# A change to a kernel

A Trainium2 kernel in raw Bass. Each change is traced through the code before it is run; then its result is given, and at the end why.

## The inputs

From the reference program:

~~~python
kernel_name = 'mk_adj_resnorm_d2_adj_r2_4769e9'
~~~

The reference program's inputs, by name, type and shape:

~~~text
x: float32 [32, 256, 128]
adj: int32 [32, 256, 256]
L0_gnn_W: float32 [128, 128]
L0_gnn_b: float32 [128]
L0_gnn_a: float32 [64, 1]
L1_gnn_W1: float32 [64, 128]
L1_gnn_b1: float32 [64]
L1_gnn_g1: float32 [64]
L1_gnn_be1: float32 [64]
L1_gnn_W2: float32 [1, 64]
L1_gnn_b2: float32 [1]
L1_gnn_Wg: float32 [128, 128]
L1_gnn_bg: float32 [128]
L1_gnn_gg: float32 [128]
L1_gnn_beg: float32 [128]
L1_gnn_Wt: float32 [128, 256]
L1_gnn_bt: float32 [128]
~~~

## The kernel

This version passes the check below. Parts that the changes do not touch are left out, as marked.

~~~python
from contextlib import ExitStack
import concourse.bass as bass
from concourse import mybir
ALU = mybir.AluOpType
ACT = mybir.ActivationFunctionType
AX = mybir.AxisListType
F32 = mybir.dt.float32
I32 = mybir.dt.int32
P = 128
EPS = 1e-5
MASKED = -float(2 ** 53)
ABS_BITS = 0x7FFFFFFF
def gnn_pair_kernel(nc, x, adj, W0, b0, a0, W1, b1, g1, be1, W2, b2, Wg, bg, gg, beg, Wt, bt, out):
    B, N, C = x.shape
    O = W1.shape[0]
    DH = a0.shape[0] // 2
    H = C // DH
    NT = N // P
    TILES = B * NT
    HALF = N // 2
    RING = N + HALF
    GI = 16
    CH = GI * HALF
    BANK = 512
    CHUNKS = N // GI
    PAIRS = CHUNKS // 2
    ND = 4
    HC = CH // 2
    NREC = B * PAIRS * 4
    SUMS, SQUARES = B * 192, B * 192 + B * PAIRS
    WIN = 2 * (PAIRS - 1)
    assert N == 2 * P and C == P and 2 * O == P and CHUNKS == 16 and HC == 2 * BANK
    scratch = nc.dram_tensor("ring_scores", (B, N * HALF), F32)
    kept = nc.dram_tensor("kept_h", (B, PAIRS, P, HC), F32)
    with ExitStack() as ctx:
# ... lines 36 to 39 left out
        def sem(name):
            return ctx.enter_context(nc.semaphore(name))
        rows = sb("rows", [P, TILES, C])
        ring = sb("ring", [P, B * RING])
        yt = sb("yt", [P, B * N])
        diff = sb("diff", [P, ND, CH])
        hcopy = sb("hcopy", [P, 4, HC])
        habs = sb("habs", [P, 4, HC])
        ident = sb("ident", [P, P])
        w1t = sb("w1t", [P, O])
        w0v = sb("w0v", [P, C + H])
        wgt = sb("wgt", [P, P])
        wtt = sb("wtt", [P, 2, P])
        par = sb("par", [P, 64])
# ... lines 54 to 56 left out
        adjt = sb("adjt", [P, 2, NT * N], I32)
# ... lines 58 to 62 left out
        btb = sb("btb", [P, C])
        small = sb("small", [P, 64])
        em = [ring[:, q * 2048:(q + 1) * 2048] for q in range(2)]
        ex = [ring[:, 4096 + q * 2048:4096 + (q + 1) * 2048] for q in range(2)]
        pt = ring[:, 8192:8192 + NT * H * N].rearrange("p (t h n) -> p t h n", t=NT, h=H)
# ... lines 68 to 75 stand in the diff
        ablk, b0col, b0b = diff[:, 2, 768:776], diff[:, 2, 776:777], diff[:, 2, 896:1024]
        biasrow = diff[:, 2, 1024:1024 + C + H]
        wraw = diff[:, 3, 0:512].rearrange("p (k n) -> p k n", k=4)
        l0s = [diff[:, 3, 512 + q * 64:576 + q * 64].rearrange("p (k t h) -> p k t h", k=8, t=NT) for q in range(2)]
        sring = sb("sring", [P, BANK])
        prob = sb("prob", [P, NT, N])
        probt = sb("probt", [P, NT, N])
        agg = sb("agg", [P, NT, C])
        aggt = sb("aggt", [P, N])
        keptb = diff[:, 2:4, :].rearrange("p a (b n) -> p (a b) n", b=2)
        ys = [diff[:, q, 0:512] for q in range(2)]
        yz = [diff[:, q, 512:1024] for q in range(2)]
        xs = [diff[:, q, 1024:1536] for q in range(2)]
        onorm = [diff[:, 2 + q, 0:512] for q in range(2)]
        ps = [pb(f"ps{i}", [P, 2 * BANK]) for i in range(4)]
        ejp = ps[0][:, :].rearrange("p (h n) -> p h n", h=H)
        xtp = ps[1][:, 0:256]
        hp = ps[1][:, 0:NT * (C + H)].rearrange("p (t n) -> p t n", t=NT)
# ... lines 94 to 101 stand in the diff
        agp = ps[3][:, BANK:BANK + 256]
        yp = ps[3][:, BANK + 256:2 * BANK]
        w_loaded = sem("w_loaded")
        ident_zero = sem("ident_zero")
        ident_done = sem("ident_done")
# ... lines 107 to 119 left out
        mask_ready = sem("mask_ready")
        xit_ready = sem("xit_ready")
        xit_copied = sem("xit_copied")
        ej_ready = sem("ej_ready")
# ... lines 124 to 126 left out
        em_ready = sem("em_ready")
        mj_ready = sem("mj_ready")
        l0_small = sem("l0_small")
        bias_ready = sem("bias_ready")
        exp_done = sem("exp_done")
        pmax_done = sem("pmax_done")
        pt_ready = sem("pt_ready")
        pt_copied = sem("pt_copied")
# ... lines 135 to 140 stand in the diff
        ln_small = sem("ln_small")
        ln_var = sem("ln_var")
        ln_sqrt = sem("ln_sqrt")
        ln_ready = sem("ln_ready")
        ln_row = sem("ln_row")
# ... lines 146 to 150 left out
        h_ready = sem("h_ready")
        even_done = sem("even_done")
        st_sum = sem("st_sum")
        odd_done = sem("odd_done")
# ... lines 155 to 167 left out
        b_h = sem("b_h")
        b_copy = sem("b_copy")
        b_kept = sem("b_kept")
        sr_ready = sem("sr_ready")
# ... lines 172 to 210 left out
        def pair_windows(b, j):
            k, tp = j // 2, j % 2
            base = b * RING + 2 * HALF // 2 * tp + 8 * k
            step = HALF // 2
            xj = ring_ap(base + 1, [[step, 2], [1, 8], [1, HALF]])
            xi_ = ring_ap(base, [[step, 2], [1, 8], [0, HALF]])
            return xj, xi_
        def chunk4(buf):
# ... lines 219 to 221 left out
        def _(sp):
            rows_in = x.rearrange("b n c -> (b n) c").rearrange("(t p) c -> p t c", p=P)
            def load_l0(b, q):
                if not isinstance(b, int) or b >= 2:
                    sp.wait_ge(xit_ready, b - 1)
                    sp.wait_ge(em_ready, 2 * b - 2)
# ... lines 228 to 235 left out
            with sp.Fori(2, B - 1, 2) as b:
                load_l0(b, 0)
                load_l0(b + 1, 1)
            def keep(b, k):
                sp.wait_ge(kept_copied, b * PAIRS + k + 1)
                sp.dma_start(kept[b, k, :, :], hcopy[:, k % 4, :]).then_inc(kept_stored[k % 4], 16)
            with sp.Fori(0, B) as b:
                for k in range(PAIRS):
                    keep(b, k)
            for q in range(4):
                sp.wait_ge(kept_stored[q], 16 * B * PAIRS // 4)
            sp.wait_ge(params_ready, 1)
            def load_kept(b, k, free):
                if not free:
                    sp.wait_ge(sr_ready, b * PAIRS + k - 3)
# ... lines 251 to 256 left out
            def store_scores(b):
                sp.wait_ge(sr_copied, b + 1)
                for t in range(4):
                    sp.dma_start(scratch[b, t * (N // 4) * HALF:(t + 1) * (N // 4) * HALF].rearrange("(p n) -> p n", p=16),
                                 sring[32 * t:32 * t + 16, :]).then_inc(sr_stored, 16)
            def load_blocks(b, first):
# ... lines 263 to 267 left out
                base = b * (N * HALF)
                for n, (off, width) in enumerate([(0, P - 1), (P - 1, P), (P * (HALF - 1) + N - 1, P),
                                                  (P * (HALF - 1) + P - 1, P)]):
                    dst = ub[:, n, P - width:P]
                    sp.dma_start(dst, bass.AP(scratch, base + off, [[HALF - 1, P], [1, width]])).then_inc(u_loaded, 16)
            def graph(b, lead=False, first=False):
                for k in range(PAIRS):
                    load_kept(b, k, lead and k < 4)
                    if not lead:
                        if k == 3:
                            load_adj2(b - 1, first)
                        if k == 4:
                            store_scores(b - 1)
                        if k == 6:
                            load_blocks(b - 1, first)
            graph(0, lead=True)
            graph(1, first=True)
            with sp.Fori(2, B) as b:
                graph(b)
# ... lines 287 to 293 left out
            with sp.Fori(0, TILES // 4 - 1, 2) as g:
# ... lines 295 to 299 left out
        def _(pool):
            nc.gpsimd.memset(ident[:, :], 0.0).then_inc(ident_zero, 1)
            pool.wait_ge(ident_zero, 1)
            nc.gpsimd.affine_select(out=ident[:, :], in_=ident[:, :], compare_op=ALU.not_equal, fill=1.0, base=0,
                                    pattern=[[-1, P]], channel_multiplier=1).then_inc(ident_done, 1)
            nc.gpsimd.memset(band[:, :, :], 1.0).then_inc(band_one, 1)
            pool.wait_ge(band_one, 1)
            for n, (base, cm, step) in enumerate([(-1, -1, 1), (0, 1, -1), (-1, 1, -1), (-1, -1, 1)]):
                last = nc.gpsimd.affine_select(out=band[:, n, :], in_=band[:, n, :], compare_op=ALU.is_ge, fill=0.0,
# ... lines 309 to 314 stand in the diff
            with pool.Fori(0, TILES // 4 - 1, 2) as g:
                keep_rows(g, 0)
                keep_rows(g + 1, 1)
            def mask_blocks(b):
                pool.wait_ge(u_loaded, 64 * (b + 1))
                nc.gpsimd.tensor_tensor(ub[:, :, :], ub[:, :, :], band[:, :, :], ALU.mult).then_inc(u_masked, 1)
            with pool.Fori(0, B) as b:
                mask_blocks(b)
            def x_part(g, q):
                if not isinstance(g, int) or g >= 2:
                    pool.wait_ge(o_ready, g - 1)
                nc.gpsimd.tensor_copy(xs[q].rearrange("p (b n) -> p b n", b=2),
                                      ring_ap(g * 2 * RING, [[RING, 2], [1, N]])).then_inc(xs_ready, 1)
            pool.wait_ge(y_copied, B)
            pool.wait_ge(b_h, B * PAIRS)
            x_part(0, 0)
            x_part(1, 1)
            with pool.Fori(2, TILES // 4 - 1, 2) as g:
# ... lines 333 to 335 left out
        def _(act):
            act.dma_start(w0raw, W0).then_inc(w_loaded, 16)
            act.dma_start(wraw[0:O, 0, :], W1).then_inc(w_loaded, 16)
# ... lines 339 to 341 left out
            for h in range(H):
                act.dma_start(ablk[DH * h:DH * (h + 1), h:h + 1], a0[0:DH, :]).then_inc(a_loaded, 16)
                act.dma_start(ablk[DH * h:DH * (h + 1), H + h:H + h + 1], a0[DH:2 * DH, :]).then_inc(a_loaded, 16)
# ... lines 345 to 347 left out
            for col, v in enumerate([b1, g1, be1]):
                for half in range(2):
                    act.dma_start(par[half * O:(half + 1) * O, col:col + 1],
                                  v.rearrange("(n a) -> n a", a=1)).then_inc(par_loaded, 16)
            for half in range(2):
                act.dma_start(par[half * O:(half + 1) * O, 3:4], W2.rearrange("a n -> n a")).then_inc(par_loaded, 16)
            act.dma_start(par[:, 4:5], b2.rearrange("(a n) -> a n", a=1).to_broadcast([P, 1])).then_inc(par_loaded, 16)
            for col, v in ((5, bg), (6, gg), (7, beg)):
                act.dma_start(par[:, col:col + 1], v.rearrange("(n a) -> n a", a=1)).then_inc(par_loaded, 16)
            def transposed_x(b, q):
                act.wait_ge(xit_ready, b + 1)
                nc.scalar.activation(xit[q], xtp, ACT.Copy).then_inc(xit_copied, 1)
            def exps(b, q, first=False):
# ... lines 361 to 363 left out
                for t in range(NT):
                    for h in range(H):
                        c = slice(t * 1024 + h * N, t * 1024 + (h + 1) * N)
                        nc.scalar.activation(ex[q][:, c], em[q][:, c], ACT.Exp, bias=l0s[q][:, 4, t, h:h + 1])
                        last = nc.scalar.activation(em[q][:, c], em[q][:, c], ACT.Exp, scale=0.2,
                                                    bias=l0s[q][:, 5, t, h:h + 1])
                    last.then_inc(exp_done, 1)
            def copy_weights(b, first=False):
                for t in range(NT):
                    act.wait_ge(pt_ready, 2 * b + t + 1)
                    if not first:
                        act.wait_ge(out_ready, b)
# ... lines 376 to 398 stand in the diff
                act.wait_ge(ln_tr, g + 1)
                src = ps[q][:, 0:BANK].rearrange("p (b n) -> p b n", b=2)
                nc.scalar.activation(ring_ap(g * 2 * RING, [[RING, 2], [1, N]]), src, ACT.Copy)
                nc.scalar.activation(ring_ap(g * 2 * RING + N, [[RING, 2], [1, HALF]]), src[:, :, 0:HALF],
                                     ACT.Copy).then_inc(ln_copied, 1)
            with act.Fori(0, TILES // 4 - 1, 2) as g:
                to_ring(g, 0)
                to_ring(g + 1, 1)
            def absolute(n, j):
                act.wait_ge(sub_done, n + 1)
                nc.scalar.activation(diff[:, j % ND, :], diff[:, j % ND, :], ACT.Abs).then_inc(abs_done, 1)
            def odd_sums(b, k, first=False):
                act.wait_ge(h_ready, b * CHUNKS + 2 * k + 2)
                if not (first and k < 4):
# ... lines 413 to 421 stand in the diff
                    for j in (2 * k + 2, 2 * k + 3):
                        absolute(b * CHUNKS + j, j)
                    odd_sums(b, k, first)
            absolute(0, 0)
            absolute(1, 1)
            graph_sums(0, first=True)
            with act.Fori(1, B) as b:
                graph_sums(b)
            act.wait_ge(even_done, B * PAIRS)
            means = bass.AP(yt, 1, [[B * N, P], [3, NREC]])
            m2 = bass.AP(yt, 2, [[B * N, P], [3, NREC]])
            junk = habs[:, 0, 0:NREC]
            act.wait_ge(odd_done, B * PAIRS)
            nc.scalar.activation(junk, m2, ACT.Copy, accum_out=par[:, 16:17]).then_inc(st_act, 1)
            act.wait_ge(st_small, 2)
            act.wait_ge(st_act, 1)
            nc.scalar.activation(junk, means, ACT.Square, bias=par[:, 18:19], accum_out=par[:, 19:20]).then_inc(st_act, 1)
            act.wait_ge(st_small, 14)
            nc.scalar.activation(par[:, 36:37], par[:, 35:36], ACT.Sqrt).then_inc(st_act, 1)
            act.wait_ge(st_small, 18)
            nc.scalar.activation(par[:, 41:42], par[:, 39:40], ACT.Abs).then_inc(st_act, 1)
            act.wait_ge(params_ready, 1)
            for q in range(4):
                act.wait_ge(kept_stored[q], 16 * B * PAIRS // 4)
            def evacuate(b, k, lead=False):
                n = b * PAIRS + k
                act.wait_ge(b_h, n + 1)
                if not (lead and k < 2):
                    act.wait_ge(sr_ready, n - 1)
# ... lines 451 to 456 stand in the diff
            def take_scores(b, first):
                act.wait_ge(sr_ready, PAIRS * (b + 1))
                if not first:
                    act.wait_ge(sr_stored, 64 * b)
                nc.scalar.activation(sring[:, :], srp, ACT.Copy).then_inc(sr_copied, 1)
            def exponentials(b):
                act.wait_ge(sc_max, b + 1)
                for t in range(NT):
                    last = nc.scalar.activation(prob[:, t, :], prob[:, t, :], ACT.Exp, bias=small[:, 2 + t:3 + t],
                                                accum_out=small[:, 4 + t:5 + t])
                last.then_inc(prob_ready, 1)
            def probs_out(b):
                act.wait_ge(probt_ready, b + 1)
                nc.scalar.activation(probt[:, :, :], ppt.rearrange("p (t n) -> p t n", t=NT), ACT.Copy).then_inc(probt_copied, 1)
            def aggt_out(b):
                act.wait_ge(aggt_ready, b + 1)
                nc.scalar.activation(aggt[:, :], agp, ACT.Copy).then_inc(aggt_copied, 1)
            def y_out(b):
# ... lines 475 to 483 stand in the diff
                        if k == 6:
                            exponentials(b - 1)
                        if k == 7:
                            probs_out(b - 1)
                        if k == 2 and not first:
# ... lines 489 to 498 stand in the diff
            exponentials(B - 1)
            probs_out(B - 1)
            aggt_out(B - 1)
            y_out(B - 1)
# ... lines 503 to 505 left out
            def norm_y(g, q, first=False):
                if not first:
                    act.wait_ge(ys_ready, g - 1)
                nc.scalar.activation(yz[q], bass.AP(yt, g * BANK, [[B * N, P], [1, BANK]]), ACT.Identity,
                                     scale=small[:, 12:13], bias=small[:, 13:14]).then_inc(ys_z, 1)
            norm_y(0, 0, True)
            norm_y(1, 1, True)
            with act.Fori(2, TILES // 4 - 1, 2) as g:
# ... lines 514 to 518 left out
        def _(pe):
            pe.wait_ge(ident_done, 1)
            pe.wait_ge(w_loaded, 64)
            tw = ps[0]
            nc.tensor.transpose(tw[:, 0:P], w0raw, ident[:, :])
            nc.tensor.transpose(tw[:, P:P + O], wraw[0:O, 0, :], ident[0:O, 0:O])
            nc.tensor.transpose(tw[:, 2 * P:3 * P], wraw[:, 1, :], ident[:, :])
            nc.tensor.transpose(tw[:, 3 * P:4 * P], wraw[:, 2, :], ident[:, :])
            nc.tensor.transpose(tw[:, 4 * P:5 * P], wraw[:, 3, :], ident[:, :]).then_inc(wt_ready, 1)
            pe.wait_ge(w_copied, 1)
            pe.wait_ge(a_loaded, 16 * (2 * H + 1))
            nc.tensor.matmul(ps[1][:, 0:2 * H], w0tr, ablk, start=True, stop=True).then_inc(v_ready, 1)
            pe.wait_ge(cb_copied, 1)
            nc.tensor.matmul(ps[1][:, 512:512 + H], vjb[:, 0, :], ablk[:, 0:H], start=True, stop=False)
            nc.tensor.matmul(ps[1][:, 512:512 + H], vjb[:, 0, :], ablk[:, H:2 * H], start=False, stop=True).then_inc(cb_ready, 1)
            pe.wait_ge(v_copied, 1)
            def front(b, q, first=False):
                pe.wait_ge(xi_loaded[q], 8 * (b - q) + 16)
                if not first:
                    pe.wait_ge(ei_ready, b)
                for t in range(NT):
                    last = nc.tensor.transpose(xtp[:, t * P:(t + 1) * P], xi[q][:, t, :], ident[:, :])
                last.then_inc(xit_ready, 1)
                pe.wait_ge(xit_copied, b + 1)
                for t in range(NT):
                    last = nc.tensor.matmul(hp[:, t, :], xit[q][:, t * P:(t + 1) * P], w0v[:, :], start=True, stop=True)
                last.then_inc(hp_ready, 1)
                if not first:
                    pe.wait_ge(em_ready, 2 * b)
                for h in range(H):
                    last = nc.tensor.matmul(ejp[:, h, :], vjb[:, h, :], xit[q], start=True, stop=True)
                last.then_inc(ej_ready, 1)
            def transpose_weights(b, q, first=False):
                for t in range(NT):
                    pe.wait_ge(pmax_done, 2 * b + t + 1)
                    if not first:
                        pe.wait_ge(pt_copied, 2 * b + t - 1)
                    for jt in range(NT):
                        for h in range(H):
                            c = t * 1024 + h * N + jt * P
                            last = nc.tensor.transpose(ptp[t][:, jt * 512 + h * P:jt * 512 + (h + 1) * P],
                                                       ex[q][:, c:c + P], ident[:, :])
                    last.then_inc(pt_ready, 1)
            def weighted_sums(b, q, first=False):
# ... lines 563 to 566 left out
                else:
                    pe.wait_ge(row_ready, b)
                for dst, values in ((outp, True), (denp, False)):
                    for jt in range(NT):
                        for h in range(H):
                            w = hval[q][:, jt, h * DH:(h + 1) * DH] if values else ones
                            last = nc.tensor.matmul(dst[h * DH:(h + 1) * DH, :], w, pt[:, jt, h, :],
# ... lines 574 to 597 stand in the diff
            weighted_sums(B - 2, 0)
            sums_to_rows(B - 2)
            transpose_weights(B - 1, 1)
            weighted_sums(B - 1, 1)
            sums_to_rows(B - 1)
            def transpose_rows(g, q, first=False):
# ... lines 604 to 606 left out
                for t in range(4):
                    last = nc.tensor.transpose(ps[q][:, t * P:(t + 1) * P], onorm[q][:, t * P:(t + 1) * P], ident[:, :])
                last.then_inc(ln_tr, 1)
            transpose_rows(0, 0, True)
            transpose_rows(1, 1, True)
            with pe.Fori(2, TILES // 4 - 1, 2) as g:
# ... lines 613 to 630 stand in the diff
                for j in range(CHUNKS):
                    stat_chunk(b, j)
            for j in range(2):
                stat_chunk(B, j)
            pe.wait_ge(st_small, 3)
            nc.tensor.matmul(ps[2][:, 0:1], diag[:, :], par[:, 17:18], start=True, stop=True).then_inc(st_pe, 1)
            pe.wait_ge(st_small, 10)
            nc.tensor.matmul(ps[2][:, 512:514], diag[:, :], par[:, 28:30], start=True, stop=True).then_inc(st_pe, 1)
            pe.wait_ge(st_small, 21)
            nc.tensor.matmul(ps[2][:, 0:2], agg[0:O, 0, :], par[0:O, 42:44], start=True, stop=True).then_inc(st_pe, 1)
            pe.wait_ge(params_ready, 1)
            def score_products(k):
                for w in (wlin, wabs):
                    for t in range(4):
                        if w is wabs:
                            src = habs[:, 2 * (k % 2) + t // 2, :]
                        else:
                            src = keptb[:, k % 4, :] if t // 2 else hcopy[:, k % 2, :]
                        last = nc.tensor.matmul(srp[32 * t:32 * t + 32, :], w[:, WIN - 2 * k:WIN - 2 * k + 32],
                                                src[:, (t % 2) * BANK:(t % 2 + 1) * BANK],
                                                start=(k == 0 and w is wlin), stop=(k == PAIRS - 1 and w is wabs),
                                                skip_group_check=True)
                last.then_inc(sr_ready, 1)
            def pair(b, k, lead=False):
                n = b * PAIRS + k
# ... lines 656 to 662 stand in the diff
                    if k == 1 and not lead:
                        pe.wait_ge(sr_copied, b)
                    score_products((k - 1) % PAIRS)
            def scores(b):
                pe.wait_ge(u_masked, b + 1)
                nc.tensor.matmul(scp[:, 0:256], ident[:, :], ub[:, 0:2, :], start=True, stop=False, skip_group_check=True)
                nc.tensor.matmul(scp[:, 256:512], ident[:, :], ub[:, 2:4, :], start=False, stop=False, skip_group_check=True)
                for n, m in enumerate((0, 2, 1, 3)):
                    nc.tensor.matmul(scp[:, n * P:(n + 1) * P], ub[:, m, :], ident[:, :], start=False, stop=False,
                                     skip_group_check=True)
                for n in (0, 3):
                    last = nc.tensor.matmul(scp[:, n * P:(n + 1) * P], ident[:, :], diag[:, :], start=False, stop=(n == 3),
                                            skip_group_check=True)
                last.then_inc(sc_ready, 1)
            def transpose_probs(b):
                pe.wait_ge(prob_ready, b + 1)
                for t in range(NT):
                    for jt in range(NT):
                        last = nc.tensor.transpose(ppt[:, jt * N + t * P:jt * N + (t + 1) * P],
                                                   prob[:, t, jt * P:(jt + 1) * P], ident[:, :])
# ... lines 683 to 691 left out
            def transpose_agg(b):
                pe.wait_ge(agg_copied, b + 1)
                for t in range(NT):
                    last = nc.tensor.transpose(agp[:, t * P:(t + 1) * P], agg[:, t, :], ident[:, :])
# ... lines 696 to 699 left out
            def graph(b, lead=False, first=False):
                for k in range(PAIRS):
                    pair(b, k, lead)
                    if not lead:
                        if k == 5:
                            scores(b - 1)
                        if k == 7:
                            transpose_probs(b - 1)
                        if k == 0 and not first:
                            aggregate(b - 2)
                        if k == 2 and not first:
                            transpose_agg(b - 2)
                        if k == 3 and not first:
                            second_projection(b - 2)
            graph(0, lead=True)
            graph(1, first=True)
            with pe.Fori(2, B) as b:
                graph(b)
            pe.wait_ge(b_copy, B * PAIRS)
            pe.wait_ge(b_kept, B * PAIRS)
            score_products(PAIRS - 1)
# ... lines 721 to 728 left out
            def output(g, q, first=False):
# ... lines 730 to 733 left out
                for t in range(4):
                    nc.tensor.matmul(ps[q][:, t * C:(t + 1) * C], xs[q][:, t * P:(t + 1) * P], wtt[:, 0, :],
                                     start=True, stop=False)
                    last = nc.tensor.matmul(ps[q][:, t * C:(t + 1) * C], ys[q][:, t * P:(t + 1) * P], wtt[:, 1, :],
# ... lines 738 to 741 left out
            with pe.Fori(2, TILES // 4 - 1, 2) as g:
# ... lines 743 to 745 left out
        def _(dve):
# ... lines 747 to 751 left out
            dve.wait_ge(a_loaded, 16 * (2 * H + 1))
            v.tensor_copy(vjb[:, 0, :], bass.AP(b0col.tensor, b0col.offset, [list(b0col.ap[0]), [0, P]])).then_inc(cb_copied, 1)
            dve.wait_ge(wt_ready, 1)
            tw = ps[0]
            v.tensor_copy(w0tr, tw[:, 0:P]).then_inc(w_copied, 1)
            v.tensor_copy(w1t[:, :], tw[:, P:P + O])
# ... lines 758 to 763 left out
            v.tensor_copy(w0v[:, C:C + H], ps[1][:, 0:H])
            v.tensor_copy(vjb, bass.AP(ps[1], H, [[2 * BANK, P], [1, H], [0, P]]))
            v.tensor_copy(biasrow[:, C:C + H], ps[1][:, 512:512 + H])
            dve.wait_ge(b0b_loaded, 16)
            v.tensor_copy(biasrow[:, 0:C], b0b).then_inc(v_copied, 1)
            dve.wait_ge(v_copied, 1)
            def bcast(ap, dims):
                return bass.AP(ap.tensor, ap.offset, [list(ap.ap[0])] + dims)
            def front(b, q, first=False):
                k = l0s[q]
# ... lines 774 to 792 stand in the diff
                    c = slice(t * 1024, (t + 1) * 1024)
                    v.tensor_tensor(ex[q][:, c], ex[q][:, c], em[q][:, c], ALU.max).then_inc(pmax_done, 1)
            def maxima(b, q, first=False):
                k = l0s[q]
                for t in range(NT):
                    dve.wait_ge(em_ready, 2 * b + t + 1)
                    v.tensor_reduce(k[:, 1, t, :], em[q][:, t * 1024:(t + 1) * 1024].rearrange("p (h n) -> p h n", h=H),
# ... lines 800 to 802 left out
                v.tensor_tensor(k[:, 2], k[:, 0], k[:, 1], ALU.add).then_inc(l0_small, 1)
# ... lines 804 to 808 left out
                v.scalar_tensor_tensor(out=k[:, 7], in0=k[:, 2], scalar=0.2, in1=k[:, 3], op0=ALU.mult,
                                       op1=ALU.subtract).then_inc(l0_small, 1)
                dve.wait_ge(l0_small, 4 * b + 4)
                if not first:
                    dve.wait_ge(exp_done, 2 * b - 2)
# ... lines 814 to 828 stand in the diff
                    v.bn_stats(bass.AP(row_stat, (NT * b + t) * 6, [[TILES * 6, P], [1, 6]]),
                               bass.AP(rows, (NT * b + t) * C, [[TILES * C, P], [1, C]])).then_inc(row_stats, 1)
            front(0, 0, True)
            maxima(0, 0, True)
            front(1, 1, True)
            weights(0, 0)
            maxima(1, 1, True)
            dve.wait_ge(rows_loaded, 64)
# ... lines 837 to 852 stand in the diff
                me, mo = row_stat[:, :, 1], row_stat[:, :, 4]
                ve, vo = row_stat[:, :, 2], row_stat[:, :, 5]
                v.tensor_tensor(mu[:, :], me, mo, ALU.add).then_inc(done, 1)
                v.tensor_tensor(rstd[:, :], ve, vo, ALU.add).then_inc(done, 1)
                v.tensor_tensor(me, me, mo, ALU.subtract).then_inc(done, 1)
                dve.wait_ge(done, base + 3)
                v.tensor_tensor(me, me, me, ALU.mult).then_inc(done, 1)
                v.tensor_scalar(rstd[:, :], rstd[:, :], 1.0 / C, EPS, ALU.mult, ALU.add).then_inc(done, 1)
                v.tensor_scalar(mu[:, :], mu[:, :], 0.5, None, ALU.mult).then_inc(done, 1)
                dve.wait_ge(done, base + 6)
                v.scalar_tensor_tensor(out=rstd[:, :], in0=me, scalar=0.25, in1=rstd[:, :], op0=ALU.mult,
                                       op1=ALU.add).then_inc(ready, 1)
# ... lines 865 to 867 left out
            v.reciprocal(rstd[:, :], rstd[:, :]).then_inc(ln_ready, 1)
# ... lines 869 to 880 left out
            with dve.Fori(2, TILES // 4 - 1, 2) as g:
# ... lines 882 to 886 left out
            def subtract(b, j):
                xj, xi_ = pair_windows(b, j)
                v.tensor_tensor(chunk4(diff[:, j % ND, :]), xj, xi_, ALU.subtract).then_inc(sub_done, 1)
            def subtract_half(j):
                off = j * (B // 2) * RING
                v.tensor_tensor(diff[:, j % ND, :].rearrange("p (g i) -> p g i", i=HALF),
                                ring_ap(off + HALF, [[RING, B // 2], [1, HALF]]),
                                ring_ap(off, [[RING, B // 2], [1, HALF]]), ALU.subtract).then_inc(sub_done, 1)
            def even_statistics(b, k):
# ... lines 896 to 902 stand in the diff
                dve.wait_ge(h_ready, B * CHUNKS + j + 1)
                for bank in range(2):
                    last = v.bn_stats(half_stat[:, 2 * j + bank, :], hps[j][:, bank * BANK:(bank + 1) * BANK])
                last.then_inc(half_done, 1)
            def graph_stats(b, first=False, last=False):
                for k in range(PAIRS):
                    for j in (2 * k + 2, 2 * k + 3):
                        if not (first and j < 4):
                            dve.wait_ge(h_ready, b * CHUNKS + j - 3)
                        if j < CHUNKS:
                            subtract(b, j)
                        elif last:
# ... lines 915 to 917 left out
                        if j % 2 == 0:
                            even_statistics(b, k)
                            if first and k == 0:
                                dve.wait_ge(even_done, 1)
                                v.tensor_scalar(par[:, 53:54], yt[:, 1:2], -1.0, None, ALU.mult).then_inc(shift_ready, 1)
# ... lines 923 to 925 left out
            with dve.Fori(1, B - 1) as b:
# ... lines 927 to 931 left out
            dve.wait_ge(odd_done, B * PAIRS)
            col = [par[:, i:i + 1] for i in range(64)]
            HALVES = float(NREC * 256)
            n128 = float(B * P // 2)
            NF = float(B * N * N)
# ... lines 937 to 939 left out
            v.tensor_reduce(col[20], bass.AP(yt, 1, [[B * N, P], [3, NREC]]), AX.X, ALU.add)
            v.tensor_reduce(col[48], yt[:, SUMS:SUMS + B * PAIRS], AX.X, ALU.add)
            v.tensor_reduce(col[49], yt[:, SQUARES:SQUARES + B * PAIRS], AX.X, ALU.add).then_inc(done, 1)
# ... lines 943 to 946 left out
            for half in range(2):
                v.tensor_copy(diag[0:O, half * O:(half + 1) * O], ident[0:O, 0:O])
            at(2)
            v.scalar_tensor_tensor(out=col[17], in0=col[50], scalar=0.25, in1=col[54], op0=ALU.mult, op1=ALU.add)
            v.tensor_tensor(col[52], col[50], col[53], ALU.add)
            for half in range(2):
                last = v.tensor_copy(diag[O:P, half * O:(half + 1) * O], ident[O:P, O:P])
            last.then_inc(done, 1)
            v.bn_aggr(par[:, 22:24], prob[:, 0, 0:24]).then_inc(done, 1)
            dve.wait_ge(st_pe, 1)
            v.tensor_copy(col[24], ps[2][:, 0:1]).then_inc(done, 1)
            at(5)
            v.tensor_tensor(col[25], col[18], col[24], ALU.add)
# ... lines 960 to 968 left out
            v.scalar_tensor_tensor(out=col[30], in0=col[19], scalar=256.0, in1=col[16], op0=ALU.mult, op1=ALU.add)
            v.scalar_tensor_tensor(out=col[55], in0=col[25], scalar=HALVES, in1=col[49], op0=ALU.mult, op1=ALU.add)
            v.tensor_tensor(col[51], col[51], col[52], ALU.subtract)
            v.tensor_tensor(col[31], col[27], col[23], ALU.add)
            v.tensor_scalar(col[29], col[26], -2.0 * n128, None, ALU.mult).then_inc(done, 1)
            at(9)
            v.scalar_tensor_tensor(out=col[55], in0=col[51], scalar=HALVES, in1=col[55], op0=ALU.mult,
                                   op1=ALU.add).then_inc(st_sum, 1)
            dve.wait_ge(st_sum, 1)
            v.tensor_tensor(col[30], col[30], col[55], ALU.add).then_inc(st_sum, 1)
            dve.wait_ge(st_sum, 2)
            v.scalar_tensor_tensor(out=col[28], in0=col[31], scalar=-n128, in1=col[30], op0=ALU.mult,
                                   op1=ALU.add).then_inc(done, 1)
            dve.wait_ge(st_pe, 2)
            v.tensor_tensor(col[32], col[24], col[24], ALU.mult)
            v.scalar_tensor_tensor(out=col[33], in0=col[24], scalar=-float(B * N), in1=ps[2][:, 513:514], op0=ALU.mult,
                                   op1=ALU.add).then_inc(done, 1)
            at(11)
            v.tensor_scalar(col[33], col[33], 1.0 / NF, None, ALU.mult)
            v.tensor_scalar(col[34], ps[2][:, 512:513], 2.0 / NF, EPS, ALU.mult, ALU.add).then_inc(done, 1)
# ... lines 989 to 992 left out
            v.tensor_tensor(col[37], col[33], col[24], ALU.add).then_inc(done, 1)
# ... lines 994 to 998 left out
            v.reciprocal(col[36], col[36]).then_inc(done, 1)
# ... lines 1000 to 1005 left out
            v.tensor_tensor(col[39], col[40], col[2], ALU.add).then_inc(done, 1)
            v.tensor_scalar(col[44], col[3], 0.505, None, ALU.mult)
            v.tensor_scalar(col[45], col[3], 0.495, None, ALU.mult)
            v.tensor_copy(agg[0:O, 0, :], bass.AP(par, 3, [[64, O], [0, P]])).then_inc(done, 1)
# ... lines 1010 to 1020 left out
            v.tensor_copy(col[47], ps[2][:, 1:2]).then_inc(done, 1)
            at(22)
            v.tensor_scalar(diag[:, :], ident[:, :], col[47], None, ALU.mult).then_inc(params_ready, 1)
            dve.wait_ge(params_ready, 1)
            def differences(b, k):
                xj, xi_ = pair_windows(b, 2 * k)
                v.tensor_tensor(chunk4(diff[:, k % 2, :]), xj, xi_, ALU.subtract).then_inc(b_sub, 1)
            def absolutes(b, k):
                dve.wait_ge(b_sub, b * PAIRS + k + 1)
                bits = diff[:, k % 2, :].bitcast(I32)
                v.tensor_scalar(bits, bits, ABS_BITS, None, ALU.bitwise_and).then_inc(b_abs, 1)
            def mask_scores(b):
                dve.wait_ge(adj2_loaded, 16 * (b + 1))
                mneg = adjt[:, 0, :].bitcast(F32)
                v.tensor_scalar(mneg, adjt[:, 0, :], 0, MASKED, ALU.is_le, ALU.mult).then_inc(mask2_ready, 1)
            def masked(b):
                dve.wait_ge(sc_ready, b + 1)
                dve.wait_ge(mask2_ready, b + 1)
                mneg = adjt[:, 0, :].bitcast(F32)
                v.scalar_tensor_tensor(out=prob[:, :, :].rearrange("p t n -> p (t n)"), in0=scp, scalar=col[46], in1=mneg,
                                       op0=ALU.add, op1=ALU.add).then_inc(sc_masked, 1)
# ... lines 1042 to 1045 left out
            def normalise_agg(b):
                dve.wait_ge(prob_ready, b + 1)
                v.reciprocal(small[:, 6:8], small[:, 4:6]).then_inc(den_ready, 1)
# ... lines 1049 to 1053 left out
            def y_statistics(b):
                dve.wait_ge(y_copied, b + 1)
                v.bn_stats(bass.AP(row_stat, b * 6, [[TILES * 6, P], [1, 6]]),
                           bass.AP(yt, b * N, [[B * N, P], [1, N]])).then_inc(y_stats, 1)
            def graph_scores(b, lead=False, first=False, last=False):
                for k in range(PAIRS):
                    dve.wait_ge(b_h, b * PAIRS + k + 1)
# ... lines 1061 to 1092 left out
            v.tensor_scalar(small[:, 9:10], small[:, 17:18], EPS, None, ALU.add).then_inc(d_small, 1)
            dve.wait_ge(d_sqrt, 1)
            v.reciprocal(small[:, 11:12], small[:, 10:11]).then_inc(d_small, 1)
            dve.wait_ge(d_small, 3)
            v.tensor_tensor(small[:, 12:13], small[:, 11:12], par[:, 6:7], ALU.mult).then_inc(d_small, 1)
# ... lines 1098 to 1100 left out
            v.tensor_tensor(small[:, 13:14], par[:, 7:8], small[:, 14:15], ALU.subtract).then_inc(d_par, 1)
            v.tensor_tensor(rows[:, :, :], rows[:, :, :], bass.AP(btb, 0, [[C, P], [0, TILES], [1, C]]), ALU.add).then_inc(d_small, 1)
# ... lines 1103 to 1109 left out
            def residual(g, q):
                dve.wait_ge(o_ready, g + 1)
                dst = bass.AP(rows, g * 4 * C, [[TILES * C, P], [1, 4 * C]])
                v.tensor_tensor(dst, ps[q][:, 0:BANK], dst, ALU.add).then_inc(r_ready, 1)
# ... lines 1114 to 1130 left out
            v.reciprocal(rstd[:, :], rstd[:, :]).then_inc(d_lnready, 1)
# ... lines 1132 to 1163 left out
~~~

## The check

Each version is built for the chip and then run in the instruction-level simulator with its race detector on. The run must end, and the outputs must be finite and agree with the reference within bounds. A version can fail by a data race, a semaphore race, a deadlock, NaN or inf, wrong values, a read of memory that it has not written, or a refusal by the build. The simulator fills memory that was never written with NaN and refuses most reads of bytes that still belong to an earlier tile.

## Change 1, to the kernel above

~~~diff
--- before.py
+++ after.py
@@ -68,8 +68,10 @@
         xi = [diff[:, 0, q * 256:(q + 1) * 256].rearrange("p (t c) -> p t c", t=NT) for q in range(2)]
         xit = [diff[:, 0, 512 + q * 256:512 + (q + 1) * 256] for q in range(2)]
         hval = [diff[:, 0, 1024 + q * 256:1280 + q * 256].rearrange("p (t c) -> p t c", t=NT) for q in range(2)]
-        rden = diff[:, 1, 0:N]
-        attn = diff[:, 1, N:2 * N]
+        sums = diff[:, 1, 0:2 * N]
+        attn = diff[:, 1, 768:768 + N]
+        rden = diff[:, 1, 560:560 + NT * H]
+        first_of_head = diff[:, 1, 576:576 + H]
         ones = diff[:, 1, 512:544]
         vjb = diff[:, 2, 0:H * P].rearrange("p (h n) -> p h n", h=H)
         w0raw, w0tr = diff[:, 2, 512:640], diff[:, 2, 640:768]
@@ -94,8 +96,9 @@
         outp = ps[1][:, 512:768]
         denp = ps[1][:, 768:1024]
         rowp = ps[1][:, 512:768]
+        denr = ps[1][:, 768:768 + NT * H]
         ptp = [ps[2], ps[3]]
-        hps = [ps[0], ps[1]]
+        hps = ps
         srp = ps[2][:, 0:BANK]
         scp = ps[2][:, BANK:2 * BANK]
         ppt = ps[3][:, 0:BANK]
@@ -135,6 +138,9 @@
         out_ready = sem("out_ready")
         rden_ready = sem("rden_ready")
         attn_ready = sem("attn_ready")
+        sums_copied = sem("sums_copied")
+        pick_ready = sem("pick_ready")
+        pick_zero = sem("pick_zero")
         rowt_ready = sem("rowt_ready")
         row_ready = sem("row_ready")
         row_stats = sem("row_stats")
@@ -309,6 +315,10 @@
                                                base=base, pattern=[[step, P]], channel_multiplier=cm)
             last.then_inc(band_ready, 1)
             nc.gpsimd.memset(ub[:, :, :], 0.0).then_inc(ub_zero, 1)
+            nc.gpsimd.memset(first_of_head, 0.0).then_inc(pick_zero, 1)
+            pool.wait_ge(pick_zero, 1)
+            nc.gpsimd.affine_select(out=first_of_head, in_=first_of_head, compare_op=ALU.not_equal, fill=1.0, base=0,
+                                    pattern=[[-DH, H]], channel_multiplier=1).then_inc(pick_ready, 1)
             def keep_rows(g, q):
                 pool.wait_ge(ln_row, g + 1)
                 nc.gpsimd.tensor_copy(rows[:, bass.ds(g * 4, 4), :], onorm[q].rearrange("p (t c) -> p t c", t=4)).then_inc(ln_stored, 1)
@@ -376,23 +386,33 @@
                     nc.scalar.activation(pt[:, :, :, t * P:(t + 1) * P],
                                          ptp[t][:, :].rearrange("p (j h n) -> p j h n", j=NT, h=H),
                                          ACT.Copy).then_inc(pt_copied, 1)
+            def copy_sums(b, first=False):
+                act.wait_ge(out_ready, b + 1)
+                if not first:
+                    act.wait_ge(rowt_ready, b)
+                nc.scalar.activation(sums, ps[1][:, 512:1024], ACT.Copy).then_inc(sums_copied, 1)
             transposed_x(0, 0)
             transposed_x(1, 1)
             exps(0, 0, True)
+            transposed_x(2, 0)
             copy_weights(0, True)
-            transposed_x(2, 0)
             exps(1, 1, True)
             with act.Fori(2, B - 3, 2) as b:
                 for q in range(2):
+                    copy_sums(b + q - 2, isinstance(b, int) and b + q == 2)
+                    transposed_x(b + q + 1, 1 - q)
                     copy_weights(b + q - 1)
-                    transposed_x(b + q + 1, 1 - q)
                     exps(b + q, q)
+            copy_sums(B - 4)
+            transposed_x(B - 1, 1)
             copy_weights(B - 3)
-            transposed_x(B - 1, 1)
             exps(B - 2, 0)
+            copy_sums(B - 3)
             copy_weights(B - 2)
             exps(B - 1, 1)
+            copy_sums(B - 2)
             copy_weights(B - 1)
+            copy_sums(B - 1)
             act.wait_ge(ln_var, 1)
             nc.scalar.activation(rstd[:, :], rstd[:, :], ACT.Sqrt).then_inc(ln_sqrt, 1)
             def to_ring(g, q):
@@ -413,9 +433,9 @@
                     act.wait_ge(kept_stored[k % 4], 32 * b + 16 * (k // 4))
                 if first and k == 0:
                     act.wait_ge(shift_ready, 1)
-                nc.scalar.activation(hcopy[:, k % 4, :], hps[1][:, :], ACT.Identity,
+                nc.scalar.activation(hcopy[:, k % 4, :], hps[2 * (k % 2) + 1][:, :], ACT.Identity,
                                      accum_out=bass.AP(yt, SUMS + b * PAIRS + k, [[B * N, P], [1, 1]])).then_inc(kept_copied, 1)
-                nc.scalar.activation(habs[:, k % 4, :], hps[1][:, :], ACT.Square, bias=par[:, 53:54],
+                nc.scalar.activation(habs[:, k % 4, :], hps[2 * (k % 2) + 1][:, :], ACT.Square, bias=par[:, 53:54],
                                      accum_out=bass.AP(yt, SQUARES + b * PAIRS + k, [[B * N, P], [1, 1]])).then_inc(odd_done, 1)
             def graph_sums(b, first=False):
                 for k in range(PAIRS):
@@ -451,6 +471,10 @@
                 nc.scalar.activation(hcopy[:, k % 2, :], hps[k % 2][:, :], ACT.Copy)
                 nc.scalar.activation(habs[:, 2 * (k % 2), :], hps[k % 2][:, :], ACT.Abs, scale=par[:, 38:39],
                                      bias=par[:, 39:40]).then_inc(b_copy, 1)
+            def kept_absolutes(b, k, lead=False):
+                n = b * PAIRS + k
+                if not (lead and k < 2):
+                    act.wait_ge(sr_ready, n - 1)
                 act.wait_ge(kept_loaded[k % 4], 32 * b + 16 * (k // 4) + 16)
                 nc.scalar.activation(habs[:, 2 * (k % 2) + 1, :], keptb[:, k % 4, :], ACT.Abs, scale=par[:, 38:39],
                                      bias=par[:, 39:40]).then_inc(b_kept, 1)
@@ -475,9 +499,13 @@
                 act.wait_ge(y_ready, b + 1)
                 nc.scalar.activation(bass.AP(yt, b * N, [[B * N, P], [1, N]]), yp, ACT.Identity,
                                      bias=par[:, 5:6]).then_inc(y_copied, 1)
-            def graph(b, lead=False, first=False):
+            def graph(b, lead=False, first=False, last=False):
                 for k in range(PAIRS):
                     evacuate(b, k, lead)
+                    if k < PAIRS - 1:
+                        kept_absolutes(b, k + 1, lead)
+                    elif not last:
+                        kept_absolutes(b + 1, 0)
                     if not lead:
                         if k == 1:
                             take_scores(b - 1, first)
@@ -489,10 +517,12 @@
                             aggt_out(b - 2)
                         if k == 3 and not first:
                             y_out(b - 2)
+            kept_absolutes(0, 0, True)
             graph(0, lead=True)
             graph(1, first=True)
-            with act.Fori(2, B) as b:
+            with act.Fori(2, B - 1) as b:
                 graph(b)
+            graph(B - 1, last=True)
             take_scores(B - 1, False)
             aggt_out(B - 2)
             y_out(B - 2)
@@ -574,24 +604,28 @@
                                                     start=(jt == 0), stop=(jt == NT - 1))
                 last.then_inc(out_ready, 1)
             def sums_to_rows(b):
-                pe.wait_ge(attn_ready, b + 1)
-                for t in range(NT):
-                    last = nc.tensor.transpose(rowp[:, t * P:(t + 1) * P], attn[:, t * P:(t + 1) * P], ident[:, :])
+                pe.wait_ge(sums_copied, b + 1)
+                for t in range(NT):
+                    nc.tensor.transpose(rowp[:, t * P:(t + 1) * P], sums[:, t * P:(t + 1) * P], ident[:, :])
+                for t in range(NT):
+                    last = nc.tensor.matmul(denr[:, t * H:(t + 1) * H], sums[:, N + t * P:N + (t + 1) * P], first_of_head,
+                                            start=True, stop=True)
                 last.then_inc(rowt_ready, 1)
+            pe.wait_ge(pick_ready, 1)
             front(0, 0, True)
             front(1, 1)
+            front(2, 0)
             transpose_weights(0, 0, True)
-            front(2, 0)
             weighted_sums(0, 0, True)
             with pe.Fori(2, B - 3, 2) as b:
                 for q in range(2):
                     sums_to_rows(b + q - 2)
+                    front(b + q + 1, 1 - q)
                     transpose_weights(b + q - 1, 1 - q)
-                    front(b + q + 1, 1 - q)
                     weighted_sums(b + q - 1, 1 - q)
             sums_to_rows(B - 4)
+            front(B - 1, 1)
             transpose_weights(B - 3, 1)
-            front(B - 1, 1)
             weighted_sums(B - 3, 1)
             sums_to_rows(B - 3)
             transpose_weights(B - 2, 0)
@@ -613,18 +647,18 @@
                 transpose_rows(g, 0)
                 transpose_rows(g + 1, 1)
             pe.wait_ge(ln_copied, TILES // 4)
-            def project(j):
+            def project(j, buf):
                 for m in range(4):
                     half, bank = m % 2, m // 2
-                    last = nc.tensor.matmul(hps[j % 2][half * O:(half + 1) * O, bank * BANK:(bank + 1) * BANK],
+                    last = nc.tensor.matmul(hps[buf][half * O:(half + 1) * O, bank * BANK:(bank + 1) * BANK],
                                             w1t[:, :], diff[:, j % ND, m * BANK:(m + 1) * BANK], start=True, stop=True)
                 return last
             def stat_chunk(b, j, first=False):
                 n, m = b * CHUNKS + j, b * PAIRS + j // 2
                 pe.wait_ge(abs_done, n + 1)
-                if not (first and j < 2):
-                    pe.wait_ge(odd_done if j % 2 else even_done, m)
-                project(j).then_inc(h_ready, 1)
+                if not (first and j < 4):
+                    pe.wait_ge(odd_done if j % 2 else even_done, m - 1)
+                project(j, j % 4).then_inc(h_ready, 1)
             for j in range(CHUNKS):
                 stat_chunk(0, j, True)
             with pe.Fori(1, B) as b:
@@ -656,7 +690,7 @@
                 pe.wait_ge(b_abs, n + 1)
                 if not (lead and k < 2):
                     pe.wait_ge(b_copy, n - 1)
-                project(k % 2).then_inc(b_h, 1)
+                project(k % 2, k % 2).then_inc(b_h, 1)
                 if k or not lead:
                     pe.wait_ge(b_copy, n)
                     pe.wait_ge(b_kept, n)
@@ -774,19 +808,19 @@
                 dve.wait_ge(adj_loaded[q], 8 * (b - q) + 16)
                 mneg = adjt[:, q, :].bitcast(F32)
                 v.tensor_scalar(mneg, adjt[:, q, :], 0, MASKED, ALU.is_le, ALU.mult).then_inc(mask_ready, 1)
+                dve.wait_ge(ej_ready, b + 1)
+                dve.wait_ge(mask_ready, b + 1)
+                if not first:
+                    dve.wait_ge(pmax_done, 2 * b - 2)
+                for t in range(NT):
+                    v.tensor_tensor(em[q][:, t * 1024:(t + 1) * 1024].rearrange("p (h n) -> p h n", h=H), ejp,
+                                    bcast(mneg[:, t * N:(t + 1) * N], [[0, H], [1, N]]), ALU.add).then_inc(em_ready, 1)
                 dve.wait_ge(hp_ready, b + 1)
                 if not first:
                     dve.wait_ge(out_ready, b - 1)
                 v.tensor_tensor(hval[q], hp[:, :, 0:C], bcast(biasrow, [[0, NT], [1, C]]), ALU.add).then_inc(hval_ready, 1)
                 v.tensor_tensor(k[:, 0], hp[:, :, C:C + H], bcast(biasrow[:, C:C + H], [[0, NT], [1, H]]),
                                 ALU.add).then_inc(ei_ready, 1)
-                dve.wait_ge(ej_ready, b + 1)
-                dve.wait_ge(mask_ready, b + 1)
-                if not first:
-                    dve.wait_ge(pmax_done, 2 * b - 2)
-                for t in range(NT):
-                    v.tensor_tensor(em[q][:, t * 1024:(t + 1) * 1024].rearrange("p (h n) -> p h n", h=H), ejp,
-                                    bcast(mneg[:, t * N:(t + 1) * N], [[0, H], [1, N]]), ALU.add).then_inc(em_ready, 1)
             def weights(b, q):
                 for t in range(NT):
                     dve.wait_ge(exp_done, 2 * b + t + 1)
@@ -814,15 +848,15 @@
                 v.tensor_tensor(k[:, 4], k[:, 6], k[:, 1], ALU.subtract)
                 v.scalar_tensor_tensor(out=k[:, 5], in0=k[:, 1], scalar=-0.2, in1=k[:, 7], op0=ALU.mult,
                                        op1=ALU.add).then_inc(bias_ready, 1)
-            def normalise_sums(b):
-                dve.wait_ge(out_ready, b + 1)
-                v.reciprocal(rden, denp).then_inc(rden_ready, 1)
-                dve.wait_ge(rden_ready, b + 1)
-                v.tensor_tensor(attn, outp, rden, ALU.mult).then_inc(attn_ready, 1)
             def add_rows(b):
                 dve.wait_ge(rowt_ready, b + 1)
+                v.reciprocal(rden, denr).then_inc(rden_ready, 1)
+                dve.wait_ge(rden_ready, b + 1)
+                v.tensor_tensor(attn.rearrange("p (h d) -> p h d", d=DH), rowp.rearrange("p (h d) -> p h d", d=DH),
+                                bcast(rden, [[1, NT * H], [0, DH]]), ALU.mult).then_inc(attn_ready, 1)
+                dve.wait_ge(attn_ready, b + 1)
                 both = bass.AP(rows, NT * C * b, [[TILES * C, P], [1, NT * C]])
-                v.tensor_tensor(both, both, rowp, ALU.add).then_inc(row_ready, 1)
+                v.tensor_tensor(both, both, attn, ALU.add).then_inc(row_ready, 1)
             def row_statistics(b):
                 dve.wait_ge(row_ready, b + 1)
                 for t in range(NT):
@@ -837,16 +871,13 @@
             with dve.Fori(2, B - 1, 2) as b:
                 for q in range(2):
                     front(b + q, q)
-                    normalise_sums(b + q - 2)
                     weights(b + q - 1, 1 - q)
                     add_rows(b + q - 2)
                     maxima(b + q, q)
                     row_statistics(b + q - 2)
-            normalise_sums(B - 2)
             weights(B - 1, 1)
             add_rows(B - 2)
             row_statistics(B - 2)
-            normalise_sums(B - 1)
             add_rows(B - 1)
             row_statistics(B - 1)
             def row_moments(base, done, ready):
@@ -896,7 +927,7 @@
                 dve.wait_ge(h_ready, b * CHUNKS + 2 * k + 1)
                 for bank in range(2):
                     dst = bass.AP(yt, b * (PAIRS * 12) + (2 * k + bank) * 6, [[B * N, P], [1, 6]])
-                    last = v.bn_stats(dst, hps[0][:, bank * BANK:(bank + 1) * BANK])
+                    last = v.bn_stats(dst, hps[2 * (k % 2)][:, bank * BANK:(bank + 1) * BANK])
                 last.then_inc(even_done, 1)
             half_stat = prob[:, 0, 0:24].rearrange("p (n s) -> p n s", s=6)
             def half_statistics(j):
~~~

### Trace

1. Hunks in order.
   - Aliases in `diff[:, 1]`: `sums` 0:512, `attn` 768:1024, `rden` 560:568, `first_of_head` 576:580, with `ones` kept at 512:544 (H = 4, DH = 32).
   - PSUM: `denr = ps[1][:, 768:776]`; `hps = ps`, four buffers.
   - Semaphores `sums_copied`, `pick_ready`, `pick_zero`.
   - GpSimd builds `first_of_head`.
   - ACT: new `copy_sums`; `transposed_x` moves ahead of `copy_weights`.
   - ACT `odd_sums` reads `hps[2 * (k % 2) + 1]`.
   - ACT: `kept_absolutes` is split from `evacuate` and issued one pair ahead in `graph`; the last graph is peeled.
   - PE: `sums_to_rows` works from `sums`; `front` moves before `transpose_weights`.
   - PE: `project(j, buf)`, with `stat_chunk` waiting for m - 1.
   - DVE: `front` forms `em` before `hval`; `normalise_sums` is folded into `add_rows`; `even_statistics` reads `hps[2 * (k % 2)]`.

2. New aliases. Do they overlap? 0:512, 512:544, 560:568, 576:580 and 768:1024 are disjoint. `first_of_head` is zeroed, then `pool.wait_ge(pick_zero, 1)`, then filled with 1 where p - 32h = 0. PE has `pe.wait_ge(pick_ready, 1)` before its first use. The bytes are written before they are read.

3. Row arithmetic. `denr[n, t*4+h]` is the sum over p of `sums[p, N+t*128+n]` times the pick, that is the denominator in partition 32h. `denp` is filled per head on 32 partitions through `ones`, so row 32h represents its head. `rowp` viewed as (8, 32) meets `rden` at index t*4+h. Each DVE instruction takes at most one PSUM tensor, which is legal. The values match the old formula.

4. Bank 1 of `ps[1]`. Can PE overwrite what ACT still reads? `sums_to_rows(b)` waits for `sums_copied` b+1, and `copy_sums(b)` waits for `out_ready` b+1. `weighted_sums(b+1)` waits for `row_ready` b+1, which follows both `attn_ready` and the DVE reads of `denr` and `rowp`. The Trainium skill's page on PSUM makes any two engines on one bank and quadrant an error; here the waits keep them apart. `sums` itself is reused only after `act.wait_ge(rowt_ready, b)`. For b = 0 inside the loop that wait is for 0 and passes at once.

5. Attention order, first trips. PE runs front 0, 1, 2, then `transpose_weights(0)`. `front(2)` needs `ei_ready` 2 (DVE `front(1)`), `xit_copied` 3 (ACT after `exps(0)`) and `em_ready` 4. None needs later PE work. DVE `front(2)` then needs `out_ready` 1, from `weighted_sums(0)`, which depends on `weights(0)`, already earlier on DVE. Next, `add_rows(0)` needs `rowt_ready` 1, from PE's `sums_to_rows(0)`, which waits for `copy_sums(0)` after `exps(1)`. PE `front(3)` needs `ei_ready` 3 and `em_ready` 6, both given by DVE `front(2)`. No cycle.

6. Last trips. ACT after its loop: sums B-4, x B-1, weights B-3, exps B-2, sums B-3, weights B-2, exps B-1, sums B-2, weights B-1, sums B-1. PE meets the same sequence, and `add_rows(B-3)` precedes `weighted_sums(B-2)`. Counts close.

7. DVE `front` reorder. `em[q]` is still guarded by `pmax_done` 2b-2 and `hp` by `hp_ready`. `k[:, 0]` is now written after `em`; `maxima` reads it in `k[:, 2]`, behind the reduces. The line waiting on them is left out, so nothing is concluded from it.

8. Four statistics buffers. Chunk j goes to buffer j % 4, last used by chunk j-4, pair m-2. Its reader brings the count to m-1, exactly the new wait. For j = 4: `even_done` 1. For j = 0 of graph B: `even_done` 8B-1, chunk 12 of the last graph. Odd chunk 2k+1 lies in buffer 2(k%2)+1, as ACT now reads. The half chunks use buffers 0 and 1, where `half_statistics` reads. `ps[2]` is next written after `st_small` 3, from the later statistics work. Sound.

9. Kept absolutes run ahead. With n = 8b+k, `kept_absolutes(b, k)` has `act.wait_ge(sr_ready, n - 1)`; it protects `habs[:, 2*(k%2)+1]` until the products of pair n-2 are done. In the lead graph, after `evacuate(0, 1)` comes `kept_absolutes(0, 2)`, waiting for `sr_ready` 1. PE pair(0, 1) projects, waits for `b_copy` 1 and `b_kept` 1, then runs `score_products(0)`. Lead graphs skip the `sr_copied` wait, so 1 arrives. Later lead trips go the same way.

10. Does the same hold at graph 1, where `take_scores` enters? PE count first: graph 0 issues products for pairs 0 to 6, so `sr_ready` = 7. Pair(1, 0) projects, waits for `b_copy` 8 and `b_kept` 8, and issues `score_products(7)`: `sr_ready` = 8. ACT supplies both: `evacuate(0, 7)` gives `b_copy` 8, and `kept_absolutes(0, 7)`, issued after `evacuate(0, 6)`, gives `b_kept` 8.

11. ACT in graph 1. k = 0: `evacuate(1, 0)` waits for `sr_ready` 7; `kept_absolutes(1, 1)` has n = 9 and waits for 8. Both pass. k = 1: `evacuate(1, 1)` waits for `b_h` 10 and `sr_ready` 8; PE posts `b_h` 10 in pair(1, 1) right after its projection, so this passes. Next on ACT is `kept_absolutes(b, k + 1, lead)` = `kept_absolutes(1, 2)`, n = 10, waiting for `sr_ready` 9. Only after it comes `if k == 1: take_scores(b - 1, first)`, the source of `sr_copied` 1.

12. PE in pair(1, 1): `b_copy` 9 and `b_kept` 9 are met by `evacuate(1, 0)` and `kept_absolutes(1, 0)`. Then `if k == 1 and not lead: pe.wait_ge(sr_copied, b)` waits for `sr_copied` 1. `sr_ready` 9 comes from `score_products(0)` directly after that wait. So PE waits for `sr_copied` 1, which ACT posts after its wait for `sr_ready` 9, which PE posts after `sr_copied` 1.

13. Is there another source? The only printed increment of `sr_ready` ends `score_products`, and the only one of `sr_copied` is in `take_scores`; both queues are in program order. Before the change ACT reached `take_scores` after waits of `sr_ready` 8 only, so no cycle existed. The circle does not depend on timing.

14. Other places. The peeled `graph(B - 1, last=True)` omits only the non-existent `kept_absolutes(B, 0)`, so the `b_kept` total stays 8B. The loop graphs contain the same circle but are never reached.

15. Weighing. The attention rewrite and the four-buffer statistics close on their waits, so no earlier fault was found. The score phase stops at pair 1 of graph 1 on every schedule, ACT and PE holding each other. The forecast is a hang.

Verdict before the run: it deadlocks (chance of passing: 3 in 100).

### Result

The version deadlocked.

~~~text
DeadlockException: Deadlock detected!
simulate(): machine quiescent with 47 timeline(s) still parked — deadlock:
  core 0 I-1123: parked on SemWait { wait: SyncWait { sync_type: semaphore, id: 178, ant_name: Some("sr_ready"), wait_mode: sem_ge_imm, wait_value: Some(9), wait_reg: None }, receive_overhead_ns: 4 }
  core 0 I-203: parked on SemWait { wait: SyncWait { sync_type: semaphore, id: 178, ant_name: Some("sr_ready"), wait_mode: sem_ge_imm, wait_value: Some(9), wait_reg: None }, receive_overhead_ns: 0 }
  core 0 I-2240: parked on SemWait { wait: SyncWait { sync_type: semaphore, id: 179, ant_name: Some("sr_copied"), wait_mode: sem_ge_imm, wait_value: Some(1), wait_reg: None }, receive_overhead_ns: 29 }
  core 0 I-3753: parked on SemWait { wait: SyncWait { sync_type: semaphore, id: 175, ant_name: Some("b_h"), wait_mode: sem_ge_imm, wait_value: Some(11), wait_reg: None }, receive_overhead_ns: 7 }
[cut]
~~~

## Trying a fix

Step 12 found it: the waits for `sr_ready` 9 and `sr_copied` 1 are its circle of `kept_absolutes(1, 2)` and PE's pair(1, 1). `take_scores` has to precede that early wait; moving it keeps the prefetch. `b_h` 11 follows. The message is cut.

~~~diff
--- before.py
+++ after.py
@@ -503,4 +503,6 @@
                 for k in range(PAIRS):
                     evacuate(b, k, lead)
+                    if k == 1 and not lead:
+                        take_scores(b - 1, first)
                     if k < PAIRS - 1:
                         kept_absolutes(b, k + 1, lead)
@@ -508,6 +510,4 @@
                         kept_absolutes(b + 1, 0)
                     if not lead:
-                        if k == 1:
-                            take_scores(b - 1, first)
                         if k == 6:
                             exponentials(b - 1)
~~~

`take_scores(b - 1)` needs only `sr_ready` 8b and an older store, so `sr_copied` b arrives and PE can post 8b+1 for `kept_absolutes(b, 2)`. At every other k, the early wait for 8b+k needs only earlier ACT work. No count or buffer changes. A race or wrong value later in the score phase, which the hang hid, remains possible, partly because left-out lines hold waits there; the printed waits make it unlikely. Chance of passing: 91 in 100.

The patched version passed the check.

The pass confirms that placing `take_scores` before the early wait at `k == 1` breaks the circle, and that nothing hidden behind it fails the check; the patched version was not run on a chip. The patch cures the fault. `kept_absolutes` still runs one pair ahead everywhere. It gives up only that, at pair 1, the absolutes for pair 2 now queue behind the copy of the scores, including its `sr_stored` wait.

## Why change 1 failed

The rule that decides the case is in the code: each engine follows its own program order, and two waits close a circle when the post that each engine's wait needs stands behind the other engine's wait.

Before the change, the kept half was part of `evacuate`, so in graph 1 `take_scores` was preceded by waits for `sr_ready` of no more than 8.

A chip would hang as well: the same two waits can never be satisfied, which the Trainium skill's page on debugging hangs lists as a usual cause.

The trace in hindsight. Steps 11 and 12 decided the case, and both hold.

The failing run reached graph 1 of the score phase, so the attention and statistics phases of steps 4 to 6 and 8 do not deadlock. The patched version keeps those parts, and its pass settles their ordering for the checker.

Step 7 left `k[:, 0]` against `maxima` open on left-out lines; the patched version settles that for the checker too.

To carry over. When a wait is moved earlier on an engine, check each post that now stands behind it: whether the engine that must satisfy the wait needs that post first, directly or through another engine, counted at the first iteration where both apply.
